# A change to a kernel

A Trainium2 kernel in raw Bass. Each change is traced through the code before it is run; then its result is given, and at the end why.

## The inputs

From the reference program:

~~~python
kernel_name = 'mk_xattn_seq_d2_seqx_r4_294ca2'
~~~

The reference program's inputs, by name, type and shape:

~~~text
x: float32 [16, 112, 320]
ctx_768: float32 [16, 375, 192]
L0_xattn_Wq: float32 [320, 320]
L0_xattn_Wk: float32 [192, 320]
L0_xattn_Wv: float32 [192, 320]
L0_xattn_Wq_ca: float32 [4, 320]
L0_xattn_Wk_ca: float32 [192, 320]
L0_xattn_Wv_ca: float32 [192, 320]
L0_xattn_Wout: float32 [320, 320]
L0_xattn_b_out: float32 [320]
L1_xattn_Wq: float32 [320, 320]
L1_xattn_Wk: float32 [192, 320]
L1_xattn_Wv: float32 [192, 320]
L1_xattn_Wo: float32 [320, 320]
L1_xattn_bo: float32 [320]
~~~

## The kernel

This version passes the check below. Parts that the changes do not touch are left out, as marked.

~~~python
from contextlib import ExitStack
import concourse.bass as bass
from concourse import mybir
F32 = mybir.dt.float32
F32R = mybir.dt.float32r
ALU = mybir.AluOpType
ACT = mybir.ActivationFunctionType
AX = mybir.AxisListType.X
B, SQ, HID = 16, 112, 320
SK, CAD, NTOK = 375, 192, 4
SKE = SK - NTOK
SKP = SK + 1
H0, D0 = 8, 40
H1, D1 = 20, 16
KC, NKC = 125, 3
P = 128
SCALE0 = float(D0) ** -0.5
SCALE1 = float(D1) ** -0.5
KV_COLS = 1344
W_K0, W_K1, W_V0, W_V1 = 0, 320, 704, 1024
C_KV = 0
C_WQ0 = 2 * KV_COLS
# ... lines 23 to 25 left out
C_ALL = C_WO0 + 3 * HID
SLOTS, LAG, GROUP = 7, 2, 4
G0, G1 = H0 // GROUP, H1 // GROUP
SLOT_L1 = 2
M_ROW0, M_ROW1 = 3 * D0, 3 * D1
DMAS_K0, DMAS_K1 = 9, 24
MT_BUFS = 4
UNITS = [
    ([("W2", 1), ("K1_0", 0)], [("K1_1", 0), ("q1T_0", -1)]),
    ([("q1T_1", -1), ("q1T_2", -1), ("q0", 1)], [("N1a", -2), ("p3T", 0), ("K1_2", 0)]),
    ([("V1_0", 0), ("N1b", -2), ("V1_1", 0)], [("hn1T", -2), ("V1_2", 0)]),
    ([("q0T_0", 1), ("S2_0", 1), ("S2_1", 1)], [("out1", -2)]),
    ([("K0_0", 1), ("K0_1", 1)], [("N0", 0), ("q0T_1", 1), ("T2_0", 1)]),
    ([("hn0T", 0), ("T2_1", 1), ("K0_2", 1)], [("out0", 0), ("PV2", 1)]),
    ([("V0_0", 1), ("x1T", 0)], [("q1", 0), ("S3", 1), ("V0_1", 1), ("V0_2", 1)]),
]
FIRST_UNITS = ["W2", "q0", "K0_0", "K0_1", "K0_2", "S2_0", "S2_1", "q0T_0", "q0T_1", "T2_0", "T2_1", "PV2", "S3",
               "V0_0", "V0_1", "V0_2"]
ITERATIONS = range(0, B + 2)
def units_of(t, i, phase):
    return [(name, t + off) for name, off in UNITS[i][phase]
            if 0 <= t + off < B and not (off == 1 and t < 0)]
ORDER = [(name, 0) for name in FIRST_UNITS] + [
    u for t in ITERATIONS for i in range(SLOTS) for phase in (0, 1) for u in units_of(t, i, phase)]
AT = {u: n for n, u in enumerate(ORDER)}
SCORED = {}
# ... lines 52 to 57 left out
GROUPS = list(SCORED.values())
NUMBER = {g: n for n, g in enumerate(GROUPS)}
def filled(name, b):
    return AT[name, b] + 1
def bank(name, b):
    return AT[name, b] % 2
def drained(name, b):
    return AT[name, b] // 2 + 1
def scored_at(t, i, before=0):
    n = SLOTS * t + i - before
    return SCORED.get((n // SLOTS, n % SLOTS))
def heads_of(g):
    layer, _, k = g
    return range(GROUP * k, GROUP * k + GROUP)
def m_column(layer, j):
    return j if layer == 0 else 2 * (j % 2) + j // 2
def st_place(layer, j, c):
    if layer == 0:
        return c, SQ * j
    odd, pair = j % 2, j // 2
    return (odd, SQ * (2 * c + pair)) if c < 2 else (2, SQ * (2 * odd + pair))
def xattn_kernel(nc, xT, xpad, ctxT, caS, caT, w_all, w_ca, wqT, bd96, consts, bias, out):
    g_rows = nc.dram_tensor("g_rows", [B, 3, 32, HID], F32, kind="Internal").ap()
    with ExitStack() as ctx:
        def sb(name, shape, dt=F32):
            return ctx.enter_context(nc.sbuf_tensor(name, shape, dt))
        def sem(name):
            return ctx.enter_context(nc.semaphore(name))
        WH = sb("WH", [P, C_ALL], F32R)
        WL = sb("WL", [P, C_ALL], F32R)
        arena = sb("arena", [P, 4928])
        stage = sb("stage", [P, 4, NKC, SKP])
        PT = arena[:, 0:2688].rearrange("p (s k n) -> p s k n", s=2, k=NKC)
# ... lines 91 to 93 left out
        k1_hi, k1_lo, k0_hi, k0_lo = (stage[:, i] for i in range(4))
        k0_stack = sb("k0_stack", [P, H0, SKP], F32R)
        k1_stack = [sb(f"k1_stack{i}", [P, H1 // 2, SKP], F32R) for i in range(2)]
        v0 = sb("v0", [P, NKC, H0 * 64])
        v1 = [sb(f"v1_{i}", [P, NKC, H1 * 32]) for i in range(2)]
        ctx_raw = sb("ctx_raw", [P, 2, SKP])
        ctx_hi = sb("ctx_hi", [P, 2, SKP], F32R)
        ctx_lo = sb("ctx_lo", [P, SKP], F32R)
        x_raw = sb("x_raw", [P, 3, SQ])
        x_hi = sb("x_hi", [P, 3, SQ], F32R)
        x_lo = sb("x_lo", [P, 2, SQ], F32R)
        qn = sb("qn", [SQ, H1 * 64], F32R)
        q0T = sb("q0T", [P, H0, SQ], F32R)
        q1T = [sb(f"q1T{i}", [P, H1 // 2, SQ], F32R) for i in range(2)]
# ... lines 108 to 140 left out
        p3T = sb("p3T", [96, SQ], F32R)
# ... lines 142 to 149 left out
        g_hi, g_lo = (v1[i][:, 0:2, :].rearrange("p k n -> p (k n)").rearrange("p (m n) -> p m n", m=4)
                      for i in range(2))
        def weight_part(i, whole):
            if i in (1, 3):
                kv = whole[:, C_KV:C_WQ0].rearrange("p (c n) -> p c n", c=2)
                return kv[:, :, W_K0:W_K0 + HID] if i == 1 else kv[:, :, W_K1:KV_COLS]
            return whole[:, {0: slice(C_WQ0, C_WQ1), 2: slice(C_WQ1, C_WO0), 4: slice(C_WO0, C_ALL)}[i]].unsqueeze(1)
# ... lines 157 to 164 left out
        bankS = ctx.enter_context(nc.psum_tensor("bankS", [P, 2, 512], F32))
        bankST = ctx.enter_context(nc.psum_tensor("bankST", [P, NKC, 512], F32))
        bankO = ctx.enter_context(nc.psum_tensor("bankO", [P, 512], F32))
        bankX = [ctx.enter_context(nc.psum_tensor(f"bankX{i}", [P, 512], F32)) for i in range(2)]
# ... lines 169 to 179 left out
        zeroed = sem("zeroed")
        v_cleared = sem("v_cleared")
# ... lines 182 to 187 left out
        g_split = sem("g_split")
        g_stored = sem("g_stored")
# ... lines 190 to 193 left out
        xp_loaded = sem("xp_loaded")
        k0_stacked = sem("k0_stacked")
        k1_stacked = [sem(f"k1_stacked{i}") for i in range(2)]
        scores_done = sem("scores_done")
        max_done = sem("max_done")
        mT_done = sem("mT_done")
        mT_copied = sem("mT_copied")
        m0_placed = sem("m0_placed")
        m1_placed = sem("m1_placed")
        st_done = sem("st_done")
# ... lines 204 to 207 left out
        unit_filled = sem("unit_filled")
        bank_drained = [sem(f"bank_drained{i}") for i in range(2)]
# ... lines 210 to 218 left out
        ctx_split = sem("ctx_split")
# ... lines 220 to 233 left out
        pool_chain = sem("pool_chain")
        splits = {u: n for n, u in enumerate(u for u in ORDER if u[0] in ("hn0T", "x1T", "hn1T"))}
        recips = {u: n for n, u in enumerate(u for u in ORDER if u[0] in ("N0", "N1a", "N1b"))}
        block = ctx.enter_context(nc.Block())
        @block.sync
        def _(sp):
            xT_cols = xT.rearrange("b p c q -> p b (c q)")
# ... lines 241 to 243 left out
            def load_weights(i):
                sp.dma_start(raw_weights[i], weight_part(i, w_all)).then_inc(w_loaded[i], 16)
            def load_x(b):
                if b > 0:
                    sp.wait_ge(x_split, b)
                    sp.wait_ge(ca_split, b)
                    sp.wait_ge(unit_filled, filled("W2", b - 1))
                sp.dma_start(x_raw[:, :, :].rearrange("p c q -> p (c q)").unsqueeze(1), xT_cols[:, b:b + 1, :])\
                    .then_inc(x_loaded, 16)
                sp.dma_start(ca_raw[:, :].unsqueeze(1), caS_cols[:, b:b + 1, :]).then_inc(ca_loaded, 16)
            def load_ctx(b):
                if b > 0:
                    sp.wait_ge(ctx_split, b)
                sp.dma_start(ctx_raw[:, :, :].rearrange("p c n -> p (c n)").unsqueeze(1), ctx_cols[:, b:b + 1, :])\
                    .then_inc(ctx_loaded, 16)
            def load_xp(b):
                if b > 0:
                    sp.wait_ge(xb_ready, b)
                    sp.wait_ge(unit_filled, filled("PV2", b - 1))
                sp.dma_start(xp[:, :].unsqueeze(1), xp_cols[:, b:b + 1, :]).then_inc(xp_loaded, 16)
            def stack_k0(b):
                if b == 0:
                    sp.wait_ge(zeroed, 4)
                else:
                    sp.wait_ge(st_done, NUMBER[0, b - 1, 1] + 1)
                sp.wait_ge(bank_drained[bank("K0_2", b)], drained("K0_2", b))
                for r in range(3):
                    nch = 3 if r < 2 else 2
                    for part, src in enumerate((k0_lo, k0_hi, k0_hi)):
                        to = D0 * part
                        sp.dma_start(k0_stack[to:to + D0, r:r + 3 * (nch - 1) + 1:3, :].bitcast(F32),
                                     src[D0 * r:D0 * r + D0, 0:nch, :]).then_inc(k0_stacked, 16)
            def stack_k1(b):
                if b == 0:
                    sp.wait_ge(zeroed, 4)
                elif b >= 2:
                    sp.wait_ge(st_done, NUMBER[1, b - 2, G1 - 1] + 1)
                sp.wait_ge(bank_drained[bank("K1_2", b)], drained("K1_2", b))
                dst = k1_stack[b % 2]
                for r in range(8):
                    nch = 3 if r < 4 else 2
                    for part, src in enumerate((k1_lo, k1_hi, k1_hi)):
                        to = 64 * (r % 2) + D1 * part
                        sp.dma_start(dst[to:to + D1, r // 2:r // 2 + 4 * (nch - 1) + 1:4, :].bitcast(F32),
                                     src[D1 * r:D1 * r + D1, 0:nch, :]).then_inc(k1_stacked[b % 2], 16)
            def place_m(g):
                layer, b, k = g
                n = NUMBER[g]
                src = mT[:, n % MT_BUFS, :].bitcast(F32)
                sp.wait_ge(mT_copied, n + 1)
                if layer == 0:
                    sp.dma_start(q0T[M_ROW0:M_ROW0 + 1, GROUP * k:GROUP * k + GROUP, :].bitcast(F32),
                                 src.unsqueeze(1)).then_inc(m0_placed, 16)
                else:
                    for odd in range(2):
                        row = 64 * odd + M_ROW1
                        sp.dma_start(q1T[b % 2][row:row + 1, 2 * k:2 * k + 2, :].bitcast(F32),
                                     src[2 * odd:2 * odd + 2].unsqueeze(1)).then_inc(m1_placed, 16)
            sp.dma_start(cst[:, :], consts).then_inc(const_loaded, 16)
            sp.dma_start(bd[:, :, :], bd96).then_inc(bd_loaded, 16)
            load_x(0)
# ... lines 305 to 313 left out
            sp.dma_start(wqT_sb, wqT).then_inc(w_qT_loaded, 16)
            load_weights(2)
            sp.dma_start(bias_sb[:, :, :], bias).then_inc(bias_loaded, 16)
            stack_k0(0)
            for m in range(4):
                sp.wait_ge(g_split, m + 1)
                for part, src in enumerate((g_lo, g_hi, g_hi)):
                    sp.dma_start(g_rows[4 * m:4 * m + 4, part], src[:, m, :]).then_inc(g_stored, 16)
            load_x(1)
            for t in ITERATIONS:
                for i in range(SLOTS):
                    if scored_at(t, i, 1):
                        place_m(scored_at(t, i, 1))
                    if i == 0 and t + 1 < B:
                        load_ctx(t + 1)
                        load_xp(t + 1)
                    if i == 1 and t < B:
                        if t > 0:
                            sp.wait_ge(unit_filled, filled("out0", t - 1))
                        else:
                            sp.wait_ge(g_stored, 16 * 12)
                        sp.dma_start(gst[:, :].bitcast(F32), g_rows[t].rearrange("a r n -> (a r) n"))\
                            .then_inc(g_loaded, 16)
                    if i == 2 and t < B:
                        stack_k1(t)
                    if i == 4 and 0 <= t - 2:
                        sp.wait_ge(bank_drained[bank("out1", t - 2)], drained("out1", t - 2))
                        sp.dma_start(out[t - 2], x1b[t % 2][:, :]).then_inc(out_stored[t % 2], 16)
                    if i == 5 and t + 2 < B:
                        load_x(t + 2)
                    if i == 6 and t + 1 < B:
                        stack_k0(t + 1)
            for i in range(2):
                sp.wait_ge(out_stored[i], 16 * (B // 2))
        @block.gpsimd
        def _(pool):
            def rounded(hi, src):
                rows, cols = src.shape
                return nc.gpsimd.tensor_tensor(hi, src, one[0:rows, :].broadcast_to((rows, cols)), ALU.mult)
            def split_ca(b):
                pool.wait_ge(ca_loaded, 16 * (b + 1))
                if b > 0:
                    pool.wait_ge(unit_filled, filled("S2_1", b - 1))
                rounded(ca_st[:, :], ca_raw[:, :]).then_inc(pool_chain, 1)
                pool.wait_ge(pool_chain, 5 * b + 1)
                nc.gpsimd.tensor_tensor(ca_st[32:64, :], ca_raw[32:64, :], ca_st[32:64, :].bitcast(F32),
                                        ALU.subtract).then_inc(ca_split, 1)
            def split_x(b):
                pool.wait_ge(x_loaded, 16 * (b + 1))
                pool.wait_ge(ca_split, b + 1)
                if b > 0:
                    pool.wait_ge(unit_filled, filled("q0", b - 1))
                rounded(x_hi[:, :, :].rearrange("p c q -> p (c q)"),
                        x_raw[:, :, :].rearrange("p c q -> p (c q)")).then_inc(pool_chain, 1)
                pool.wait_ge(pool_chain, 5 * b + 2)
                nc.gpsimd.tensor_tensor(x_lo[:, :, :], x_raw[:, 0:2, :], x_hi[:, 0:2, :].bitcast(F32),
                                        ALU.subtract).then_inc(pool_chain, 1)
                pool.wait_ge(pool_chain, 5 * b + 3)
                nc.gpsimd.tensor_tensor(x_hi[64:128, 2, :], x_raw[64:128, 2, :],
                                        x_hi[64:128, 2, :].bitcast(F32), ALU.subtract).then_inc(x_split, 1)
            def split_ctx(b):
                pool.wait_ge(ctx_loaded, 16 * (b + 1))
                pool.wait_ge(x_split, b + 1)
                if b > 0:
                    pool.wait_ge(w2_expanded, b + 1)
                    pool.wait_ge(unit_filled, filled("V1_2", b - 1))
                rounded(ctx_hi[:, :, :].rearrange("p c n -> p (c n)"),
                        ctx_raw[:, :, :].rearrange("p c n -> p (c n)")).then_inc(pool_chain, 1)
                pool.wait_ge(pool_chain, 5 * b + 4)
                nc.gpsimd.tensor_tensor(ctx_lo[:, :], ctx_raw[:, 0, :], ctx_hi[:, 0, :].bitcast(F32),
                                        ALU.subtract).then_inc(pool_chain, 1)
                pool.wait_ge(pool_chain, 5 * b + 5)
                nc.gpsimd.tensor_tensor(ctx_hi[64:128, 1, :], ctx_raw[64:128, 1, :],
                                        ctx_hi[64:128, 1, :].bitcast(F32), ALU.subtract).then_inc(ctx_split, 1)
            def expand_w2(b):
                pool.wait_ge(bank_drained[bank("W2", b)], drained("W2", b))
                pool.wait_ge(ctx_split if b == 0 else x_split, b + 1)
                nc.gpsimd.tensor_tensor(
                    w2bd[:, :, :], w2s[:, :].bitcast(F32).unsqueeze(1).broadcast_to((96, H0, SQ)),
                    mask96.unsqueeze(2).broadcast_to((96, H0, SQ)), ALU.mult).then_inc(w2_expanded, 1)
            def normalise2(b):
                pool.wait_ge(rsum2_done, b + 1)
                pool.wait_ge(w2_expanded if b == 0 else ctx_split, b + 1)
                nc.gpsimd.tensor_tensor(prob2[0:SQ], prob2[0:SQ],
                                        rsum2[:, :].unsqueeze(2).broadcast_to((SQ, H0, SQ)),
                                        ALU.mult).then_inc(prob2_ready, 1)
            def add_bias1(b):
                pool.wait_ge(bank_drained[bank("out0", b)], drained("out0", b))
                if b >= 2:
                    pool.wait_ge(out_stored[b % 2], 16 * (b // 2))
                nc.gpsimd.tensor_tensor(x1b[b % 2][:, :], x1[:, :], bias_sb[:, 1, :], ALU.add)\
                    .then_inc(x1b_ready, 1)
            def add_bias0(b):
                pool.wait_ge(xp_loaded, 16 * (b + 1))
                if b == 0:
                    pool.wait_ge(bias_loaded, 16)
                else:
                    pool.wait_ge(bank_drained[bank("out0", b - 1)], drained("out0", b - 1))
                nc.gpsimd.tensor_tensor(
                    xb[:, :].rearrange("p (h d) -> p h d", h=H0),
                    xp[:, :].rearrange("p (h d) -> p h d", h=H0)[:, :, 0:D0],
                    bias_sb[:, 0, :].rearrange("p (h d) -> p h d", h=H0), ALU.add).then_inc(xb_ready, 1)
            nc.gpsimd.memset(qn[:, :].bitcast(F32), 0.0).then_inc(zeroed, 1)
            pool.wait_ge(const_loaded, 16)
            split_ca(0)
            split_x(0)
            split_ctx(0)
            expand_w2(0)
            for tile in (k0_stack, *k1_stack):
                nc.gpsimd.memset(tile[:, :, :].bitcast(F32), 1.0).then_inc(zeroed, 1)
            normalise2(0)
            add_bias0(0)
            pool.wait_ge(g_done, 4)
            nc.gpsimd.memset(v0[:, :, :], 0.0).then_inc(v_cleared, 1)
            pool.wait_ge(v_cleared, 1)
            nc.gpsimd.memset(v0[:, :, :].rearrange("p k (h d) -> p k h d", d=64)[:, :, :, D0:D0 + 1], 1.0)\
                .then_inc(zeroed, 1)
            pool.wait_ge(g_stored, 16 * 12)
            for i in range(2):
                nc.gpsimd.memset(v1[i][:, :, :], 0.0).then_inc(v_cleared, 1)
                pool.wait_ge(v_cleared, 2 + i)
                nc.gpsimd.memset(v1[i][:, :, :].rearrange("p k (h d) -> p k h d", d=32)[:, :, :, D1:D1 + 1], 1.0)\
                    .then_inc(zeroed, 1)
            for t in ITERATIONS:
                if t + 1 < B:
                    split_ca(t + 1)
                    split_x(t + 1)
                    expand_w2(t + 1)
                    split_ctx(t + 1)
                    normalise2(t + 1)
                if t < B:
                    add_bias1(t)
                if t + 1 < B:
                    add_bias0(t + 1)
        @block.scalar
        def _(act):
            def round_weights(i):
                act.wait_ge(w_loaded[i], 16)
                nc.scalar.activation(weight_part(i, WH), raw_weights[i], ACT.Copy).then_inc(w_rounded, 1)
            def round_g(m):
                act.wait_ge(g_done, m + 1)
                if m == 0:
                    act.wait_ge(gq_done, 4)
                nc.scalar.activation(g_hi[:, m, :].bitcast(F32R), g_banks[m][:, 0:HID], ACT.Copy)\
                    .then_inc(g_rounded, 1)
# ... lines 459 to 471 left out
            def exps2(b, half):
                act.wait_ge(max2_done, 2 * b + half + 1)
                X = bankX[bank(f"S2_{half}", b)]
                for h in range(4 * half, 4 * half + 4):
                    last = nc.scalar.activation(prob2[0:SQ, h, :], X[0:SQ, (h % 4) * SQ:(h % 4 + 1) * SQ], ACT.Exp,
                                                bias=negmax2[:, h:h + 1], accum_out=sum2[:, h:h + 1])
                last.then_inc(bank_drained[bank(f"S2_{half}", b)], 1)
            def unit(name, b):
                X = bankX[bank(name, b)]
# ... lines 481 to 483 left out
                if kind in ("out0", "out1", "N0", "N1a", "N1b"):
                    return
                if kind == "S2":
                    if i == 1:
                        exps2(b, 0)
                        exps2(b, 1)
                    return
                if kind == "S3":
                    act.wait_ge(bank_drained[bank("S3", b)], drained("S3", b))
                    nc.scalar.activation(p3[:, :, :], p3[:, :, :], ACT.Exp).then_inc(exp3_done, 1)
                    return
                act.wait_ge(unit_filled, filled(name, b))
                if kind == "K1":
                    if i == 0 and b >= 1:
                        act.wait_ge(k1_stacked[(b - 1) % 2], 16 * DMAS_K1 * ((b - 1) // 2 + 1))
                    rows = P if i < 2 else 64
                    nc.scalar.activation(k1_hi[0:rows, i, :].bitcast(F32R), X[0:rows, 0:SKP], ACT.Copy)\
                        .then_inc(k1_rounded, 1)
                elif kind == "K0":
                    if i == 0 and b >= 1:
                        act.wait_ge(k0_stacked, 16 * DMAS_K0 * b)
                    rows = 120 if i < 2 else 80
                    nc.scalar.activation(k0_hi[0:rows, i, :].bitcast(F32R), X[0:rows, 0:SKP], ACT.Copy)\
                        .then_inc(k0_rounded, 1)
                elif kind == "V0":
                    if i == 0 and b == 0:
                        act.wait_ge(zeroed, 5)
                    elif i == 0:
                        act.wait_ge(pv_done, NUMBER[0, b - 1, 1] + 1)
# ... lines 513 to 562 left out
            def round_p3(b):
                act.wait_ge(p3_ready, b + 1)
                src = p3[:, :, :].rearrange("p h n -> p (h n)").unsqueeze(1)
                nc.scalar.activation(p3w[:, 0:3:2, :].bitcast(F32R), src.broadcast_to((SQ, 2, H0 * NTOK)), ACT.Copy)\
                    .then_inc(p3_rounded, 1)
# ... lines 568 to 600 left out
        def _(dve):
            def split_weights(i):
                dve.wait_ge(w_rounded, {0: 1, 1: 2, 2: 3, 3: 4, 4: 5}[i])
                nc.vector.tensor_tensor(weight_part(i, WL), raw_weights[i], weight_part(i, WH).bitcast(F32),
                                        ALU.subtract).then_inc(w_split, 1)
# ... lines 606 to 624 left out
            def drain_query_keys(m):
                dve.wait_ge(gq_done, m + 1)
                nc.vector.tensor_scalar(gq[:, m, :].rearrange("p (b h k) -> p h b k", b=B, h=H0),
                                        gq_banks[m].rearrange("p (h b k) -> p h b k", h=H0, b=B), SCALE0, None,
                                        ALU.mult).then_inc(gq_drained, 1)
            def split_g(m):
                dve.wait_ge(g_rounded, m + 1)
                if m == 0:
                    dve.wait_ge(w_split, 5)
                nc.vector.tensor_tensor(g_lo[:, m, :].bitcast(F32R), g_banks[m][:, 0:HID], g_hi[:, m, :],
                                        ALU.subtract).then_inc(g_split, 1)
            def scaled_lo(dst, src, scale, hi):
                return nc.vector.scalar_tensor_tensor(out=dst, in0=src, scalar=scale, in1=hi, op0=ALU.mult,
                                                      op1=ALU.subtract)
            def maximum(g, pair):
                layer, b, k = g
                n = NUMBER[g]
                keys = SKE if layer == 0 else SK
                first, step = (2 * pair, 1) if layer == 0 else (pair, 2)
                dve.wait_ge(scores_done, 2 * n + pair + 1)
                nc.vector.tensor_reduce(negmax[:, n % 2, first:first + step + 1:step], bankS[0:SQ, :, 0:keys], axis=AX,
                                        op=ALU.max, negate=True).then_inc(max_done, 1)
            def copy_mT(g):
                n = NUMBER[g]
                dve.wait_ge(mT_done, n + 1)
                nc.vector.tensor_copy(mT[:, n % MT_BUFS, :], bank_mT).then_inc(mT_copied, 1)
            def copy_o(g):
                layer, b, k = g
                n = NUMBER[g]
                dve.wait_ge(pv_done, n + 1)
                if layer == 0:
                    dst, src = o0T[:, 2 * k:2 * k + 2, :].rearrange("p c q -> p (c q)"), bankO[:, 0:2 * SQ]
                else:
                    at = (2 + n % 2) * SQ
                    dst, src = o1T[:, k, :], bankO[:, at:at + SQ]
                nc.vector.tensor_copy(dst, src).then_inc(o_copied, 1)
            def normalised(name, b, dst, X, heads, width, d, rec, ready):
                dve.wait_ge(unit_filled, filled(name, b))
                src = X[0:SQ, 0:heads * width].rearrange("p (h w) -> p h w", h=heads)
                nc.vector.reciprocal(rec.unsqueeze(2), src[:, :, d:d + 1]).then_inc(rec_done, 1)
                dve.wait_ge(rec_done, recips[name, b] + 1)
                nc.vector.tensor_tensor(dst.rearrange("p (h d) -> p h d", h=heads), src[:, :, 0:d],
                                        rec.unsqueeze(2).broadcast_to((SQ, heads, d)), ALU.mult)\
                    .then_inc(bank_drained[bank(name, b)], 1)
            def unit(name, b):
                X = bankX[bank(name, b)]
# ... lines 671 to 734 left out
            def reciprocal2(b):
                dve.wait_ge(bank_drained[bank("S2_0", b)], drained("S2_0", b))
                dve.wait_ge(bank_drained[bank("S2_1", b)], drained("S2_1", b))
                nc.vector.reciprocal(rsum2[:, :], sum2[:, :]).then_inc(rsum2_done, 1)
            def normalise3(b):
                dve.wait_ge(exp3_done, b + 1)
                nc.vector.reduce_sum(sum3[:, :], p3[:, :, :], axis=AX).then_inc(p3_vec, 1)
                dve.wait_ge(p3_vec, 3 * b + 2)
                nc.vector.reciprocal(rsum3[:, :], sum3[:, :]).then_inc(p3_vec, 1)
                dve.wait_ge(p3_vec, 3 * b + 3)
                nc.vector.tensor_tensor(p3[:, :, :], p3[:, :, :],
                                        rsum3[:, :].unsqueeze(2).broadcast_to((SQ, H0, NTOK)), ALU.mult)\
                    .then_inc(p3_ready, 1)
            def split_p3(b):
                dve.wait_ge(p3_rounded, b + 1)
                nc.vector.tensor_tensor(p3w[:, 1, :].bitcast(F32R), p3[:, :, :].rearrange("p h n -> p (h n)"),
                                        p3w[:, 0, :], ALU.subtract).then_inc(p3_split, 1)
# ... lines 752 to 793 left out
        def _(pe):
            pe.wait_ge(const_loaded, 16)
            def token_products():
                pe.wait_ge(w_ca_loaded, 32)
                for n in range(2):
                    for c in range(3):
                        m = P if c < 2 else 64
                        for a in range(2):
                            k = P if a == 0 else 64
                            last = nc.tensor.matmul(bankST[0:m, n, c * 64:c * 64 + 64],
                                                    wca[0:k, a, n * HID + c * P:n * HID + c * P + m],
                                                    caT_sb[0:k, a, :], start=(a == 0), stop=(a == 1))
                    last.then_inc(token_done, 1)
            spans = [(0, 0, 4, True, False), (1, 3, 4, False, True), (1, 4, 7, True, False), (2, 6, 7, False, True),
                     (2, 7, 8, True, True)]
            def query_keys(m):
                if m == 0:
                    pe.wait_ge(w_qT_loaded, 16)
                    pe.wait_ge(token_drained, 1)
                for c, h0, h1, start, stop in spans:
                    k = P if c < 2 else 64
                    cols = slice(h0 * B * NTOK, h1 * B * NTOK)
                    last = nc.tensor.matmul(gq_banks[m][:, cols], wqT_sb[0:k, c, m * P:m * P + P], k2bd[0:k, c, cols],
                                            start=start, stop=stop)
                last.then_inc(gq_done, 1)
            def out_values(m):
                if m == 0:
                    pe.wait_ge(w_loaded[4], 16)
                    pe.wait_ge(token_drained, 2)
                if m >= 2:
                    pe.wait_ge(gq_drained, m - 1)
                for c in range(3):
                    k = P if c < 2 else 64
                    last = nc.tensor.matmul(g_banks[m][:, 0:HID], v2bd[0:k, c, m * P:m * P + P], wo0_raw[0:k, c, :],
                                            start=(c == 0), stop=(c == 2))
                last.then_inc(g_done, 1)
            def in_parts(dst, passes):
                for n, (lhs, rhs) in enumerate(passes):
                    last = nc.tensor.matmul(dst, lhs, rhs, start=(n == 0), stop=(n == len(passes) - 1))
                return last
            def unit(name, b):
                X = bankX[bank(name, b)]
                kind, _, i = name.partition("_")
                i = int(i or 0)
                if AT[name, b] >= 2:
                    pe.wait_ge(bank_drained[bank(name, b)], drained(name, b) - 1)
                if kind in ("K0", "K1"):
                    if kind == "K0" and i == 0:
                        pe.wait_ge(ctx_split, b + 1)
                        if b == 0:
                            pe.wait_ge(w_split, 2)
                    if kind == "K1" and i == 0 and b == 0:
                        pe.wait_ge(w_split, 4)
                    lo, m = (W_K1 + P * i, P) if kind == "K1" else (W_K0 + 120 * i, 120 if i < 2 else 80)
                    a, c = slice(lo, lo + m), slice(KV_COLS + lo, KV_COLS + lo + m)
                    last = in_parts(X[0:m, 0:SKP], [
                        (WH[:, a], ctx_hi[:, 0, :]), (WH[:, a], ctx_lo[:, :]), (WL[:, a], ctx_hi[:, 0, :]),
                        (WH[:, c], ctx_hi[:, 1, :]), (WL[:, c], ctx_hi[:, 1, :])])
                elif kind in ("V0", "V1"):
                    lo = W_V0 if kind == "V0" else W_V1
                    a, c = slice(lo, lo + HID), slice(KV_COLS + lo, KV_COLS + lo + HID)
                    k = slice(KC * i, KC * i + KC)
                    if kind == "V0" and b == 0 and i == 0:
                        pe.wait_ge(w_split, 4)
                    last = in_parts(X[0:KC, 0:HID], [
                        (ctx_hi[:, 0, k], WH[:, a]), (ctx_lo[:, k], WH[:, a]), (ctx_hi[:, 0, k], WL[:, a]),
                        (ctx_hi[:, 1, k], WH[:, c]), (ctx_hi[:, 1, k], WL[:, c])])
                elif kind in ("q0", "q1", "out0", "out1"):
                    if kind == "q0":
                        pe.wait_ge(x_split, b + 1)
# ... lines 864 to 866 left out
                    elif kind == "q1":
                        pe.wait_ge(bank_drained[bank("x1T", b)], drained("x1T", b))
                        if b == 0:
                            pe.wait_ge(w_split, 3)
# ... lines 871 to 960 left out
            def scores(g, pair):
# ... lines 962 to 967 left out
                if pair == 0 and layer == 0:
                    if k == 0:
                        pe.wait_ge(k0_stacked, 16 * DMAS_K0 * (b + 1))
                    pe.wait_ge(bank_drained[bank(f"q0T_{k}", b)], drained(f"q0T_{k}", b))
                if pair == 0 and layer == 1:
                    if k == 0:
                        pe.wait_ge(k1_stacked[b % 2], 16 * DMAS_K1 * (b // 2 + 1))
                    pe.wait_ge(bank_drained[bank(f"q1T_{k // 2}", b)], drained(f"q1T_{k // 2}", b))
                for j in range(2):
                    h = GROUP * k + 2 * pair + j
                    if layer == 0:
# ... lines 979 to 985 left out
            def transpose_m(g, attended):
                n = NUMBER[g]
                pe.wait_ge(max_done, 2 * n + 2)
                if n > 0:
                    pe.wait_ge(mT_copied, n)
                else:
                    pe.wait_ge(g_split, 4)
                if attended > 0:
                    pe.wait_ge(o_copied, attended)
                nc.tensor.transpose(bank_mT, negmax[:, n % 2, :], ident[0:SQ, 0:SQ]).then_inc(mT_done, 1)
            def shifted_scores(g):
                layer, b, k = g
                n = NUMBER[g]
                if layer == 0:
                    pe.wait_ge(m0_placed, 16 * (G0 * b + k + 1))
                else:
                    pe.wait_ge(m1_placed, 32 * (G1 * b + k + 1))
                if n > 0:
                    pe.wait_ge(exp_done, n)
                if layer == 0:
# ... lines 1006 to 1093 left out
def kernel(x, ctx_768, L0_xattn_Wq, L0_xattn_Wk, L0_xattn_Wv, L0_xattn_Wq_ca, L0_xattn_Wk_ca, L0_xattn_Wv_ca,
# ... lines 1095 to 1099 left out
    def rows3(w):
        return np.stack([w[..., 0:128, :], w[..., 128:256, :],
                         np.concatenate([w[..., 256:320, :]] * 2, axis=-2)], axis=-2)
# ... lines 1103 to 1112 left out
    caS = np.ascontiguousarray(np.tile(ca[:, :, indices], (1, 3 * H0, 1)))
# ... lines 1114 to 1116 left out
    def kv(rows):
        w = np.zeros((128, KV_COLS), f)
        for at, m in ((W_K0, L0_xattn_Wk), (W_K1, L1_xattn_Wk), (W_V0, L0_xattn_Wv), (W_V1, L1_xattn_Wv)):
            w[:, at:at + HID] = np.asarray(m)[rows]
        return w
    first, rest = np.arange(128), np.tile(np.arange(128, 192), 2)
# ... lines 1123 to 1150 left out
    args = [nc.dram_tensor(n, a.shape, mybir.dt.from_np(a.dtype), kind="ExternalInput").ap()
            for n, a in arrays.items()]
    out = nc.dram_tensor("out", (B, SQ, HID), F32, kind="ExternalOutput").ap()
# ... lines 1154 to 1157 left out
~~~

## The check

Each version is built for the chip and then run in the instruction-level simulator with its race detector on. The run must end, and the outputs must be finite and agree with the reference within bounds. A version can fail by a data race, a semaphore race, a deadlock, NaN or inf, wrong values, a read of memory that it has not written, or a refusal by the build. The simulator fills memory that was never written with NaN and refuses most reads of bytes that still belong to an earlier tile.

## Change 1, to the kernel above

~~~diff
--- before.py
+++ after.py
@@ -28,16 +28,16 @@
 G0, G1 = H0 // GROUP, H1 // GROUP
 SLOT_L1 = 2
 M_ROW0, M_ROW1 = 3 * D0, 3 * D1
-DMAS_K0, DMAS_K1 = 9, 24
+DMAS_K0, DMAS_K1 = 9, 12
 MT_BUFS = 4
 UNITS = [
-    ([("W2", 1), ("K1_0", 0)], [("K1_1", 0), ("q1T_0", -1)]),
-    ([("q1T_1", -1), ("q1T_2", -1), ("q0", 1)], [("N1a", -2), ("p3T", 0), ("K1_2", 0)]),
-    ([("V1_0", 0), ("N1b", -2), ("V1_1", 0)], [("hn1T", -2), ("V1_2", 0)]),
-    ([("q0T_0", 1), ("S2_0", 1), ("S2_1", 1)], [("out1", -2)]),
-    ([("K0_0", 1), ("K0_1", 1)], [("N0", 0), ("q0T_1", 1), ("T2_0", 1)]),
-    ([("hn0T", 0), ("T2_1", 1), ("K0_2", 1)], [("out0", 0), ("PV2", 1)]),
-    ([("V0_0", 1), ("x1T", 0)], [("q1", 0), ("S3", 1), ("V0_1", 1), ("V0_2", 1)]),
+    ([("W2", 1), ("V1_0", -1)], [("q1T_0", -1), ("V1_1", -1), ("q1T_1", -1)]),
+    ([("V1_2", -1), ("q1T_2", -1), ("K1_0", 0)], [("N1a", -2), ("q0", 1), ("p3T", 0)]),
+    ([("K1_1", 0), ("N1b", -2), ("S2_0", 1)], [("hn1T", -2), ("K1_2", 0), ("S2_1", 1)]),
+    ([("K0_0", 1), ("q0T_0", 1)], [("K0_1", 1), ("out1", -2)]),
+    ([("N0", 0), ("K0_2", 1), ("q0T_1", 1)], [("hn0T", 0), ("T2_0", 1), ("V0_0", 1)]),
+    ([("T2_1", 1), ("out0", 0), ("V0_1", 1)], [("x1T", 0), ("PV2", 1)]),
+    ([("q1", 0), ("S3", 1)], [("V0_2", 1)]),
 ]
 FIRST_UNITS = ["W2", "q0", "K0_0", "K0_1", "K0_2", "S2_0", "S2_1", "q0T_0", "q0T_1", "T2_0", "T2_1", "PV2", "S3",
                "V0_0", "V0_1", "V0_2"]
@@ -97,8 +97,8 @@
         v0 = sb("v0", [P, NKC, H0 * 64])
         v1 = [sb(f"v1_{i}", [P, NKC, H1 * 32]) for i in range(2)]
         ctx_raw = sb("ctx_raw", [P, 2, SKP])
-        ctx_hi = sb("ctx_hi", [P, 2, SKP], F32R)
-        ctx_lo = sb("ctx_lo", [P, SKP], F32R)
+        ctx_hi = [sb(f"ctx_hi{i}", [P, 2, SKP], F32R) for i in range(2)]
+        ctx_lo = [sb(f"ctx_lo{i}", [P, SKP], F32R) for i in range(2)]
         x_raw = sb("x_raw", [P, 3, SQ])
         x_hi = sb("x_hi", [P, 3, SQ], F32R)
         x_lo = sb("x_lo", [P, 2, SQ], F32R)
@@ -194,6 +194,7 @@
         xp_loaded = sem("xp_loaded")
         k0_stacked = sem("k0_stacked")
         k1_stacked = [sem(f"k1_stacked{i}") for i in range(2)]
+        k1_stacked_pool = [sem(f"k1_stacked_pool{i}") for i in range(2)]
         scores_done = sem("scores_done")
         max_done = sem("max_done")
         mT_done = sem("mT_done")
@@ -234,6 +235,14 @@
         pool_chain = sem("pool_chain")
         splits = {u: n for n, u in enumerate(u for u in ORDER if u[0] in ("hn0T", "x1T", "hn1T"))}
         recips = {u: n for n, u in enumerate(u for u in ORDER if u[0] in ("N0", "N1a", "N1b"))}
+        def k1_moves(b, r):
+            nch = 3 if r < 4 else 2
+            moves = []
+            for part, src in enumerate((k1_lo, k1_hi, k1_hi)):
+                to = 64 * (r % 2) + D1 * part
+                moves.append((k1_stack[b % 2][to:to + D1, r // 2:r // 2 + 4 * (nch - 1) + 1:4, :].bitcast(F32),
+                              src[D1 * r:D1 * r + D1, 0:nch, :]))
+            return moves
         block = ctx.enter_context(nc.Block())
         @block.sync
         def _(sp):
@@ -261,31 +270,27 @@
                     sp.wait_ge(xb_ready, b)
                     sp.wait_ge(unit_filled, filled("PV2", b - 1))
                 sp.dma_start(xp[:, :].unsqueeze(1), xp_cols[:, b:b + 1, :]).then_inc(xp_loaded, 16)
-            def stack_k0(b):
+            def stack_k0(b, rs):
                 if b == 0:
                     sp.wait_ge(zeroed, 4)
                 else:
                     sp.wait_ge(st_done, NUMBER[0, b - 1, 1] + 1)
                 sp.wait_ge(bank_drained[bank("K0_2", b)], drained("K0_2", b))
-                for r in range(3):
+                for r in rs:
                     nch = 3 if r < 2 else 2
                     for part, src in enumerate((k0_lo, k0_hi, k0_hi)):
                         to = D0 * part
                         sp.dma_start(k0_stack[to:to + D0, r:r + 3 * (nch - 1) + 1:3, :].bitcast(F32),
                                      src[D0 * r:D0 * r + D0, 0:nch, :]).then_inc(k0_stacked, 16)
-            def stack_k1(b):
+            def stack_k1(b, rs):
                 if b == 0:
                     sp.wait_ge(zeroed, 4)
                 elif b >= 2:
                     sp.wait_ge(st_done, NUMBER[1, b - 2, G1 - 1] + 1)
                 sp.wait_ge(bank_drained[bank("K1_2", b)], drained("K1_2", b))
-                dst = k1_stack[b % 2]
-                for r in range(8):
-                    nch = 3 if r < 4 else 2
-                    for part, src in enumerate((k1_lo, k1_hi, k1_hi)):
-                        to = 64 * (r % 2) + D1 * part
-                        sp.dma_start(dst[to:to + D1, r // 2:r // 2 + 4 * (nch - 1) + 1:4, :].bitcast(F32),
-                                     src[D1 * r:D1 * r + D1, 0:nch, :]).then_inc(k1_stacked[b % 2], 16)
+                for r in rs:
+                    for dst, src in k1_moves(b, r):
+                        sp.dma_start(dst, src).then_inc(k1_stacked[b % 2], 16)
             def place_m(g):
                 layer, b, k = g
                 n = NUMBER[g]
@@ -295,10 +300,8 @@
                     sp.dma_start(q0T[M_ROW0:M_ROW0 + 1, GROUP * k:GROUP * k + GROUP, :].bitcast(F32),
                                  src.unsqueeze(1)).then_inc(m0_placed, 16)
                 else:
-                    for odd in range(2):
-                        row = 64 * odd + M_ROW1
-                        sp.dma_start(q1T[b % 2][row:row + 1, 2 * k:2 * k + 2, :].bitcast(F32),
-                                     src[2 * odd:2 * odd + 2].unsqueeze(1)).then_inc(m1_placed, 16)
+                    sp.dma_start(q1T[b % 2][M_ROW1:M_ROW1 + 65:64, 2 * k:2 * k + 2, :].bitcast(F32),
+                                 src).then_inc(m1_placed, 16)
             sp.dma_start(cst[:, :], consts).then_inc(const_loaded, 16)
             sp.dma_start(bd[:, :, :], bd96).then_inc(bd_loaded, 16)
             load_x(0)
@@ -314,35 +317,38 @@
             sp.dma_start(wqT_sb, wqT).then_inc(w_qT_loaded, 16)
             load_weights(2)
             sp.dma_start(bias_sb[:, :, :], bias).then_inc(bias_loaded, 16)
-            stack_k0(0)
-            for m in range(4):
-                sp.wait_ge(g_split, m + 1)
-                for part, src in enumerate((g_lo, g_hi, g_hi)):
-                    sp.dma_start(g_rows[4 * m:4 * m + 4, part], src[:, m, :]).then_inc(g_stored, 16)
+            load_ctx(1)
             load_x(1)
+            stack_k0(0, range(3))
             for t in ITERATIONS:
                 for i in range(SLOTS):
                     if scored_at(t, i, 1):
                         place_m(scored_at(t, i, 1))
                     if i == 0 and t + 1 < B:
-                        load_ctx(t + 1)
                         load_xp(t + 1)
-                    if i == 1 and t < B:
+                    if i == 2 and t + 2 < B:
+                        load_x(t + 2)
+                        load_ctx(t + 2)
+                    if i == 3 and t < B:
                         if t > 0:
                             sp.wait_ge(unit_filled, filled("out0", t - 1))
                         else:
                             sp.wait_ge(g_stored, 16 * 12)
                         sp.dma_start(gst[:, :].bitcast(F32), g_rows[t].rearrange("a r n -> (a r) n"))\
                             .then_inc(g_loaded, 16)
-                    if i == 2 and t < B:
-                        stack_k1(t)
+                    if i == 3 and t < B:
+                        stack_k1(t, (0, 1))
+                    if i == 4 and t < B:
+                        stack_k1(t, (2,))
+                    if i == 5 and t + 1 < B:
+                        stack_k0(t + 1, (0, 1))
+                    if i == 6 and t + 1 < B:
+                        stack_k0(t + 1, (2,))
+                    if i == 6 and t < B:
+                        stack_k1(t, (3,))
                     if i == 4 and 0 <= t - 2:
                         sp.wait_ge(bank_drained[bank("out1", t - 2)], drained("out1", t - 2))
                         sp.dma_start(out[t - 2], x1b[t % 2][:, :]).then_inc(out_stored[t % 2], 16)
-                    if i == 5 and t + 2 < B:
-                        load_x(t + 2)
-                    if i == 6 and t + 1 < B:
-                        stack_k0(t + 1)
             for i in range(2):
                 sp.wait_ge(out_stored[i], 16 * (B // 2))
         @block.gpsimd
@@ -376,15 +382,17 @@
                 pool.wait_ge(x_split, b + 1)
                 if b > 0:
                     pool.wait_ge(w2_expanded, b + 1)
-                    pool.wait_ge(unit_filled, filled("V1_2", b - 1))
-                rounded(ctx_hi[:, :, :].rearrange("p c n -> p (c n)"),
+                if b >= 2:
+                    pool.wait_ge(unit_filled, filled("V1_2", b - 2))
+                hi, lo = ctx_hi[b % 2], ctx_lo[b % 2]
+                rounded(hi[:, :, :].rearrange("p c n -> p (c n)"),
                         ctx_raw[:, :, :].rearrange("p c n -> p (c n)")).then_inc(pool_chain, 1)
                 pool.wait_ge(pool_chain, 5 * b + 4)
-                nc.gpsimd.tensor_tensor(ctx_lo[:, :], ctx_raw[:, 0, :], ctx_hi[:, 0, :].bitcast(F32),
+                nc.gpsimd.tensor_tensor(lo[:, :], ctx_raw[:, 0, :], hi[:, 0, :].bitcast(F32),
                                         ALU.subtract).then_inc(pool_chain, 1)
                 pool.wait_ge(pool_chain, 5 * b + 5)
-                nc.gpsimd.tensor_tensor(ctx_hi[64:128, 1, :], ctx_raw[64:128, 1, :],
-                                        ctx_hi[64:128, 1, :].bitcast(F32), ALU.subtract).then_inc(ctx_split, 1)
+                nc.gpsimd.tensor_tensor(hi[64:128, 1, :], ctx_raw[64:128, 1, :],
+                                        hi[64:128, 1, :].bitcast(F32), ALU.subtract).then_inc(ctx_split, 1)
             def expand_w2(b):
                 pool.wait_ge(bank_drained[bank("W2", b)], drained("W2", b))
                 pool.wait_ge(ctx_split if b == 0 else x_split, b + 1)
@@ -413,6 +421,13 @@
                     xb[:, :].rearrange("p (h d) -> p h d", h=H0),
                     xp[:, :].rearrange("p (h d) -> p h d", h=H0)[:, :, 0:D0],
                     bias_sb[:, 0, :].rearrange("p (h d) -> p h d", h=H0), ALU.add).then_inc(xb_ready, 1)
+            def stack_k1(b, rs):
+                if b >= 2:
+                    pool.wait_ge(st_done, NUMBER[1, b - 2, G1 - 1] + 1)
+                pool.wait_ge(bank_drained[bank("K1_2", b)], drained("K1_2", b))
+                for r in rs:
+                    for dst, src in k1_moves(b, r):
+                        pool.dma_start(dst, src).then_inc(k1_stacked_pool[b % 2], 16)
             nc.gpsimd.memset(qn[:, :].bitcast(F32), 0.0).then_inc(zeroed, 1)
             pool.wait_ge(const_loaded, 16)
             split_ca(0)
@@ -428,23 +443,32 @@
             pool.wait_ge(v_cleared, 1)
             nc.gpsimd.memset(v0[:, :, :].rearrange("p k (h d) -> p k h d", d=64)[:, :, :, D0:D0 + 1], 1.0)\
                 .then_inc(zeroed, 1)
-            pool.wait_ge(g_stored, 16 * 12)
-            for i in range(2):
-                nc.gpsimd.memset(v1[i][:, :, :], 0.0).then_inc(v_cleared, 1)
-                pool.wait_ge(v_cleared, 2 + i)
-                nc.gpsimd.memset(v1[i][:, :, :].rearrange("p k (h d) -> p k h d", d=32)[:, :, :, D1:D1 + 1], 1.0)\
-                    .then_inc(zeroed, 1)
+            for m in range(4):
+                pool.wait_ge(g_split, m + 1)
+                for part, src in enumerate((g_lo, g_hi, g_hi)):
+                    pool.dma_start(g_rows[4 * m:4 * m + 4, part], src[:, m, :]).then_inc(g_stored, 16)
+            split_ca(1)
+            split_x(1)
             for t in ITERATIONS:
                 if t + 1 < B:
-                    split_ca(t + 1)
-                    split_x(t + 1)
                     expand_w2(t + 1)
                     split_ctx(t + 1)
                     normalise2(t + 1)
+                if t == 0:
+                    pool.wait_ge(g_stored, 16 * 12)
+                    for i in range(2):
+                        nc.gpsimd.memset(v1[i][:, :, :], 0.0).then_inc(v_cleared, 1)
+                        pool.wait_ge(v_cleared, 2 + i)
+                        nc.gpsimd.memset(v1[i][:, :, :].rearrange("p k (h d) -> p k h d", d=32)[:, :, :, D1:D1 + 1],
+                                         1.0).then_inc(zeroed, 1)
                 if t < B:
+                    stack_k1(t, range(4, 8))
                     add_bias1(t)
                 if t + 1 < B:
                     add_bias0(t + 1)
+                if t + 2 < B:
+                    split_ca(t + 2)
+                    split_x(t + 2)
         @block.scalar
         def _(act):
             def round_weights(i):
@@ -496,6 +520,7 @@
                 if kind == "K1":
                     if i == 0 and b >= 1:
                         act.wait_ge(k1_stacked[(b - 1) % 2], 16 * DMAS_K1 * ((b - 1) // 2 + 1))
+                        act.wait_ge(k1_stacked_pool[(b - 1) % 2], 16 * DMAS_K1 * ((b - 1) // 2 + 1))
                     rows = P if i < 2 else 64
                     nc.scalar.activation(k1_hi[0:rows, i, :].bitcast(F32R), X[0:rows, 0:SKP], ACT.Copy)\
                         .then_inc(k1_rounded, 1)
@@ -838,26 +863,28 @@
                 if AT[name, b] >= 2:
                     pe.wait_ge(bank_drained[bank(name, b)], drained(name, b) - 1)
                 if kind in ("K0", "K1"):
+                    hi, lo = ctx_hi[b % 2], ctx_lo[b % 2]
                     if kind == "K0" and i == 0:
                         pe.wait_ge(ctx_split, b + 1)
                         if b == 0:
                             pe.wait_ge(w_split, 2)
                     if kind == "K1" and i == 0 and b == 0:
                         pe.wait_ge(w_split, 4)
-                    lo, m = (W_K1 + P * i, P) if kind == "K1" else (W_K0 + 120 * i, 120 if i < 2 else 80)
-                    a, c = slice(lo, lo + m), slice(KV_COLS + lo, KV_COLS + lo + m)
+                    at, m = (W_K1 + P * i, P) if kind == "K1" else (W_K0 + 120 * i, 120 if i < 2 else 80)
+                    a, c = slice(at, at + m), slice(KV_COLS + at, KV_COLS + at + m)
                     last = in_parts(X[0:m, 0:SKP], [
-                        (WH[:, a], ctx_hi[:, 0, :]), (WH[:, a], ctx_lo[:, :]), (WL[:, a], ctx_hi[:, 0, :]),
-                        (WH[:, c], ctx_hi[:, 1, :]), (WL[:, c], ctx_hi[:, 1, :])])
+                        (WH[:, a], hi[:, 0, :]), (WH[:, a], lo[:, :]), (WL[:, a], hi[:, 0, :]),
+                        (WH[:, c], hi[:, 1, :]), (WL[:, c], hi[:, 1, :])])
                 elif kind in ("V0", "V1"):
-                    lo = W_V0 if kind == "V0" else W_V1
-                    a, c = slice(lo, lo + HID), slice(KV_COLS + lo, KV_COLS + lo + HID)
+                    hi, lo = ctx_hi[b % 2], ctx_lo[b % 2]
+                    at = W_V0 if kind == "V0" else W_V1
+                    a, c = slice(at, at + HID), slice(KV_COLS + at, KV_COLS + at + HID)
                     k = slice(KC * i, KC * i + KC)
                     if kind == "V0" and b == 0 and i == 0:
                         pe.wait_ge(w_split, 4)
                     last = in_parts(X[0:KC, 0:HID], [
-                        (ctx_hi[:, 0, k], WH[:, a]), (ctx_lo[:, k], WH[:, a]), (ctx_hi[:, 0, k], WL[:, a]),
-                        (ctx_hi[:, 1, k], WH[:, c]), (ctx_hi[:, 1, k], WL[:, c])])
+                        (hi[:, 0, k], WH[:, a]), (lo[:, k], WH[:, a]), (hi[:, 0, k], WL[:, a]),
+                        (hi[:, 1, k], WH[:, c]), (hi[:, 1, k], WL[:, c])])
                 elif kind in ("q0", "q1", "out0", "out1"):
                     if kind == "q0":
                         pe.wait_ge(x_split, b + 1)
@@ -972,6 +999,7 @@
                 if pair == 0 and layer == 1:
                     if k == 0:
                         pe.wait_ge(k1_stacked[b % 2], 16 * DMAS_K1 * (b // 2 + 1))
+                        pe.wait_ge(k1_stacked_pool[b % 2], 16 * DMAS_K1 * (b // 2 + 1))
                     pe.wait_ge(bank_drained[bank(f"q1T_{k // 2}", b)], drained(f"q1T_{k // 2}", b))
                 for j in range(2):
                     h = GROUP * k + 2 * pair + j
@@ -999,7 +1027,7 @@
                 if layer == 0:
                     pe.wait_ge(m0_placed, 16 * (G0 * b + k + 1))
                 else:
-                    pe.wait_ge(m1_placed, 32 * (G1 * b + k + 1))
+                    pe.wait_ge(m1_placed, 16 * (G1 * b + k + 1))
                 if n > 0:
                     pe.wait_ge(exp_done, n)
                 if layer == 0:
~~~

### Trace

1. Hunks in order.
 - `DMAS_K1` goes from 24 to 12. `UNITS` is reordered, which changes `ORDER`, `AT`, `bank` and `drained`.
 - `ctx_hi` and `ctx_lo` become pairs indexed by `b % 2`.
 - Semaphores `k1_stacked_pool[0..1]` and helper `k1_moves` are added.
 - Sync: `stack_k0` and `stack_k1` take a list of r; the layer-1 `place_m` becomes one DMA; the g stores leave; `load_ctx`, `load_x` and the gst load move.
 - Pool: `split_ctx` uses the pairs; a `stack_k1` issues DMAs for r 4..7; the g stores arrive; `split_ca`/`split_x` run one batch earlier; the v1 memsets move into t=0.
 - ACT `K1`, PE `K0/K1/V0/V1`, `scores` and `shifted_scores` follow in their operands and waits.

2. `DMAS_K1`. Sync issues r=0,1 at slot 3, r=2 at slot 4, r=3 at slot 6: 4 × 3 = 12. Pool issues r=4..7: 12. Each semaphore reaches 16·12 per batch of its parity. The scores and ACT both wait on both semaphores at `16 * DMAS_K1 * (...)`. Batch b+2 cannot add to the count early, since both issuers wait for `st_done` of the last layer-1 group of b. The counts agree.

3. Is the layer-1 `place_m` legal and right? The destination is partitions 48 and 112, two heads, 112 columns; the source is four mT rows. `m_column` gives rows 0,1 to the even half and 2,3 to the odd half, so the element orders match. The partition step is on dim 0. A rank-3 against rank-2 pair already occurs in the g store. The wait drops from 32 to 16 per group, as one DMA adds 16.

4. Pool chain. Prologue: 1 for ca, 2,3 for x, 4,5 for ctx. `split_ca(1)` gives 6, `split_x(1)` 7 and 8, then `split_ctx(1)` in t=0 gives 9 and 10, and `split_ca(2)` 11. The waits `5*b+1..5*b+5` still name the right instruction.

5. ctx pairs. `split_ctx(b)` overwrites pair b%2 after `filled("V1_2", b - 2)`. In iteration t=b-1, V1_2 of t-1=b-2 stands in slot 1, the last of the five-part users of that batch (K0, V0, K1, V1). `ctx_raw` is reloaded only after `ctx_split >= b`. Those reads are covered.

6. Does Pool's `stack_k1(0)` need the dropped `zeroed` wait? It waits for `bank_drained` of K1_2(0). V0_0(0) on ACT waited for `zeroed` 5 beforehand, and K1_2(0) needs ACT's rounding after it, if ACT walks units in `ORDER`. The memsets of the k1 stacks are numbers 3 and 4, so that chain covers them.

7. g stores on Pool. Each waits `g_split` m+1, and the v1 memsets wait for all 192 of `g_stored`; the gst load waits for the same. V1_0(0) is now in iteration 1, after these memsets. The ACT lines that wait before the v1 writes are partly left out.

8. Now the bank order. Banks alternate by `AT % 2`, and PE fills a unit only after `pe.wait_ge(bank_drained[bank(name, b)], drained(name, b) - 1)`, which is the drain of the unit two places earlier. ACT drains S2 with a special rule: `if kind == "S2": if i == 1: exps2(b, 0); exps2(b, 1)`. So S2_0's bank is released only when ACT reaches unit S2_1. In the old table `("S2_0", 1), ("S2_1", 1)` are adjacent. The new slot 2 is `[("K1_1", 0), ("N1b", -2), ("S2_0", 1)], [("hn1T", -2), ("K1_2", 0), ("S2_1", 1)]`. Does a unit between them need S2_0's bank?

9. First trips. FIRST_UNITS keeps S2_0 and S2_1 adjacent. At t=0 hn1T(-2) is filtered out by `0 <= t + off < B`, and so it is at t=1. The sequence from S2_0 is S2_0 at n, K1_2 at n+1, S2_1 at n+2. K1_2 uses the other bank. S2_1 needs S2_0's bank, and ACT, arriving at S2_1, runs `exps2(b, 0)` first, which waits only on `max2_done` 2b+1. The DVE side of S2 is left out; with a maximum per half this proceeds. These trips give no certain block.

10. Middle trip, t=2. hn1T(0) now exists. The sequence is S2_0(3) at n, hn1T(0) at n+1, K1_2(2) at n+2, S2_1(3) at n+3. K1_2(2) falls in the bank of S2_0(3). `drained(K1_2,2) - 1` equals (n+2)//2 = n//2 + 1 = `drained(S2_0,3)`. PE therefore waits at K1_2(2) for the increment made by `exps2(3, 0)`.

11. Who can make that increment? Only `last.then_inc(bank_drained[bank(f"S2_{half}", b)], 1)` in `exps2`, called at S2_1(3). ACT meets K1_2(2) before S2_1(3), and its line for K1 is `act.wait_ge(unit_filled, filled(name, b))`, which needs PE to have filled K1_2(2). PE waits for ACT's exps and ACT waits for PE's fill. ACT's queue is strict FIFO by the Trainium skill's PSUM page, so the later exps cannot overtake. The driver loop that calls `unit` is left out; it is taken to follow `ORDER`, as the drain counts `AT // 2 + 1` require of the units within a bank.

12. Could another engine release the bank? `reciprocal2` only waits on the two S2 drains, and the diff adds no other increment on them. A second drainer would also break the running count. The cycle stands, for every t from 2 to B-2 = 14.

13. Remaining moves, briefly. N0 moves to slot 4 phase 0; with `LAG` 2 the layer-0 groups would be attended by slot 3, though the lines that place them are left out. `load_x(t+2)` at slot 2 waits for W2(t+1) of slot 0 and `x_split` t+2 from the end of Pool's iteration t-1. `load_ctx(t+2)` waits for `split_ctx(t+1)`, whose V1_2(t-1) is in slot 1. Neither closes a cycle.

14. Weighing. The copies, counts and Pool chain check out in the printed lines, and nothing shown fails in t=0 or t=1. In t=2 the separated S2 pair, with hn1T between, puts K1_2 on the undrained bank of S2_0 while ACT drains it only after K1_2. That holds on every schedule. The forecast is a deadlock in iteration 2, with PE at K1_2(2) and ACT at the same unit.

Verdict before the run: it deadlocks (chance of passing: 5 in 100).

### Result

The version deadlocked.

~~~text
DeadlockException: Deadlock detected!
simulate(): machine quiescent with 36 timeline(s) still parked — deadlock:
  core 0 I-1177: parked on SemWait { wait: SyncWait { sync_type: semaphore, id: 159, ant_name: Some("rsum2_done"), wait_mode: sem_ge_imm, wait_value: Some(4), wait_reg: None }, receive_overhead_ns: 8 }
  core 0 I-202: parked on SemWait { wait: SyncWait { sync_type: semaphore, id: 135, ant_name: Some("mT_copied"), wait_mode: sem_ge_imm, wait_value: Some(12), wait_reg: None }, receive_overhead_ns: 0 }
  core 0 I-2055: parked on SemWait { wait: SyncWait { sync_type: semaphore, id: 143, ant_name: Some("unit_filled"), wait_mode: sem_ge_imm, wait_value: Some(88), wait_reg: None }, receive_overhead_ns: 8 }
  core 0 I-3760: parked on SemWait { wait: SyncWait { sync_type: semaphore, id: 146, ant_name: Some("k1_rounded"), wait_mode: sem_ge_imm, wait_value: Some(9), wait_reg: None }, receive_overhead_ns: 7 }
[cut]
~~~

## Trying a fix

Steps 10 and 11 found it: `unit_filled` 88 is K1_2(2)'s fill, awaited by ACT, and `k1_rounded` 9 its rounding. `rsum2_done` 4 is Pool's `normalise2(3)`, behind the missing exps. The message is cut. S2_1 must directly follow S2_0; moving ACT's exps would rest on left-out DVE lines.

~~~diff
--- before.py
+++ after.py
@@ -34,5 +34,5 @@
     ([("W2", 1), ("V1_0", -1)], [("q1T_0", -1), ("V1_1", -1), ("q1T_1", -1)]),
     ([("V1_2", -1), ("q1T_2", -1), ("K1_0", 0)], [("N1a", -2), ("q0", 1), ("p3T", 0)]),
-    ([("K1_1", 0), ("N1b", -2), ("S2_0", 1)], [("hn1T", -2), ("K1_2", 0), ("S2_1", 1)]),
+    ([("K1_1", 0), ("N1b", -2), ("S2_0", 1)], [("S2_1", 1), ("hn1T", -2), ("K1_2", 0)]),
     ([("K0_0", 1), ("q0T_0", 1)], [("K0_1", 1), ("out1", -2)]),
     ([("N0", 0), ("K0_2", 1), ("q0T_1", 1)], [("hn0T", 0), ("T2_0", 1), ("V0_0", 1)]),
~~~

In iteration 2 the order becomes S2_0(3), S2_1(3), hn1T(0), K1_2(2). hn1T reuses S2_0's bank and K1_2 reuses S2_1's, and ACT runs both `exps2` calls before it reaches either unit. Counts follow `ORDER`, so none needs editing, and no space is added. The remaining risk is a later cycle or race that the stop in iteration 2 hid, in left-out driver lines; passing is likelier than not. Chance of passing: 80 in 100.

The patched version passed the check.

The pass bears the cycle out: with the S2 halves adjacent, ACT has no fill to wait for between them that needs S2_0's bank. PE's own wait is not among the printed lines of the message; it follows from the code. "S2_1 must directly follow S2_0" is too strong: iterations 0 and 1 ran with K1_2, on the other bank, between them. The patch cures the fault without a new wait and gives up only the placing of hn1T and K1_2 between the halves. The patched version was not run on a chip.

## Why change 1 failed

The rule comes from the code's own waits: a unit's drain has to precede, in the draining engine's order, any wait of that engine on the fill that next needs the same bank, or on a fill that PE issues behind that one. The old `UNITS` met it by keeping `("S2_0", 1), ("S2_1", 1)` adjacent, so that `if i == 1:` cost no intervening unit its bank. A chip would be harmed too: the waits are in the program.

The trace in hindsight. Steps 10 and 11 decided it, and they hold. Step 11 took the left-out ACT loop to follow `ORDER`; the parked fill wait supports this. Step 9 assumed a DVE maximum per half in left-out lines; the failed run supports it, since Pool had passed `normalise2(1)` and `normalise2(2)`, and in those trips S2_1's fill waited for the drain of S2_0 by `exps2(b, 0)`. Step 6 rested on the same ACT order, step 7 on left-out waits before the v1 writes, and step 13 on unseen layer-0 placement; the pass of the patched version leaves no failure there in the simulator.

To carry over. When a schedule change separates two units whose drains one engine performs together at the second, recompute which units between them reuse the first one's bank, and check whether that engine, before it drains, waits on their fill or on a fill issued behind it.
